# A change to a kernel

A Trainium2 kernel in raw Bass. Each change is traced through the code before it is run; then its result is given, and at the end why.

## The inputs

The reference program's inputs, by name, type and shape:

~~~text
x: float32 [10000, 512]
src: int32 [5000]
dst: int32 [5000]
edge_attr_64: float32 [5000, 64]
L0_gnn_W_e: float32 [64, 512]
L0_gnn_b_e: float32 [512]
L0_gnn_W1: float32 [512, 1024]
L0_gnn_b1: float32 [1024]
L0_gnn_g1: float32 [1024]
L0_gnn_beta1: float32 [1024]
L0_gnn_W2: float32 [1024, 512]
L0_gnn_b2: float32 [512]
L0_gnn_g2: float32 [512]
L0_gnn_beta2: float32 [512]
L0_gnn_eps: float32 []
L0_ffn_controller: float32 [512, 16, 4]
L0_ffn_f1: float32 [512, 16, 4, 32]
L0_ffn_f2: float32 [16, 4, 32, 512]
~~~

## The kernel

This version passes the check below. Parts that the changes do not touch are left out, as marked.

~~~python
import numpy as np
import concourse.bass as bass
from concourse import mybir
from contextlib import ExitStack
F32 = mybir.dt.float32
F32R = mybir.dt.float32r
I32 = mybir.dt.int32
ALU = mybir.AluOpType
ACT = mybir.ActivationFunctionType
AX = mybir.AxisListType
N, H = 10000, 512
E, ED = 5000, 64
P = 128
KH = H // P
F = 2 * H
KF = F // P
EPS = 1e-5
# ... lines 18 to 24 stand in the diff
CW = 500
NCH = N // CW
SUB = 4
RT = CW // SUB
GT = 16
NE, NS, FF = 16, 4, 32
ES = NE * NS
GB = P // GT
TB = 8
BW = TB * P
NB = -(-N // BW)
NT = -(-N // P)
TL = NT - (NB - 1) * TB
F2P = 4
QB = ES // GT
GH = GB // 2
SLOTS = 12
HP = P // 2
XB = 2
def wait_apart(eng, met, *waits):
    found = [(sem, value if isinstance(value, int) else eng.to_reg(value)) for sem, value in waits]
    eng.wait_ge(*met)
    for sem, value in found:
        eng.wait_ge(sem, value)
def edge_aggregate(nc, sem, psum, ident, x, src, dst, edge_attr, W_e, b_e, agg, W1, w1, vectors, vec, w2, first):
    with ExitStack() as ctx:
        def sb(name, shape, dt=F32):
            return ctx.enter_context(nc.sbuf_tensor(name, shape, dt))
        zeros = first["at"][0][:, :, :].rearrange("p j h -> p (j h)")
        web = sb("web", [ED + 1, H])
        before = sb("before", [P, EW * EP])
        trash, mhalf = sb("trash", [P, EW]), sb("mhalf_e", [P, EW])
        scol, dcol = sb("scol", [P, ET], I32), sb("dcol", [P, ET], I32)
        ea = sb("ea", [EP, ET, ED])
        dcolf, cnt = sb("dcolf", [P, ET]), sb("cnt", [P, ET])
# ... lines 60 to 70 stand in the diff
        wld, const = sem("edge_w_loaded"), sem("edge_const")
        zeroed = [sem(f"zeroed{i}") for i in range(ZQ)]
        vld, w1ld, w1h, w1l = sem("vectors_loaded"), sem("w1_loaded"), sem("w1_hi_done"), sem("w1_lo_done")
# ... lines 74 to 92 stand in the diff
                sp.wait_ge(const, 2)
                sp.dma_start(scol[0:EP, :], src.rearrange("(p i) -> p i", i=ET)).then_inc(lds, 16)
                sp.dma_start(dcol[0:EP, :], dst.rearrange("(p i) -> p i", i=ET)).then_inc(ldd, 16)
                attr = edge_attr.rearrange("(p i) d -> p i d", i=ET)
                for p0, p1 in ((0, EP // 16 * 16), (EP // 16 * 16, EP)):
                    sp.dma_start(ea[p0:p1, :, :], attr[p0:p1]).then_inc(lde, 16)
                sp.dma_start(web[0:ED, :], W_e).then_inc(wld, 16)
                sp.dma_start(web[ED:ED + 1, :], b_e.rearrange("(a n) -> a n", a=1)).then_inc(wld, 16)
                sp.wait_ge(zr, 1)
                for i, (c0, c1) in enumerate(pieces):
                    if i >= ZQ:
                        sp.wait_ge(zeroed[i % ZQ], 16 * (i // ZQ))
# ... lines 105 to 125 stand in the diff
                    act.wait_ge(tpr, w + 1)
# ... lines 127 to 141 stand in the diff
                    for t in window(w):
                        act.wait_ge(cpr, t + 1)
# ... lines 144 to 156 stand in the diff
                nc.gpsimd.iota(dcol[:, :].rearrange("p (w i) -> p w i", i=EW), pattern=[[0, EN], [P, EW]], base=N,
# ... lines 158 to 164 stand in the diff
                nc.gpsimd.memset(mhalf[:, :], -0.5).then_inc(const, 1)
                pool.wait_ge(const, 6)
                nc.gpsimd.memset(eaT[ED:ED + 1, :, :], 1.0).then_inc(const, 1)
# ... lines 168 to 181 stand in the diff
                    nc.gpsimd.tensor_tensor(rs[0:EP, a:b], ve[0:EP, a:b], mhalf[0:EP, :], ALU.pow).then_inc(rst, 1)
                def scatter(w):
                    pool.wait_ge(ix, w + 1)
                    if w >= 1:
                        pool.wait_ge(sca, 16 * EW * w)
                    for t in window(w):
                        pool.wait_ge(cbr, t + 1)
                        nc.gpsimd.indirect_dma_start(
# ... lines 190 to 207 stand in the diff
                                                ALU.pow).then_inc(first["rst"], 1)
            @block.vector
            def _(dve):
                nc.vector.memset(zeros[:, :], 0.0).then_inc(zr, 1)
                nc.vector.memset(comb[:, :, :], 0.0).then_inc(zr, 1)
                dve.wait_ge(ldd, 16)
                dve.wait_ge(const, CONST)
                nc.vector.tensor_copy(dcolf[:, :], dcol[:, :]).then_inc(dcf, 1)
                dve.wait_ge(dcf, 1)
                dve.wait_ge(zr, 2)
                def matches(w):
                    a, b = w * EW, (w + 1) * EW
                    dve.wait_ge(drp, w + 1)
                    if w >= 3:
# ... lines 222 to 280 stand in the diff
                dve.wait_ge(vld, 16 * len(vec))
                nc.vector.tensor_scalar_add(first["ope"][:, :], vec["eps"][:, :], 1.0).then_inc(first["opr"], 1)
                dve.wait_ge(first["opr"], 1)
                chunk_normalize(nc, dve, first, 0, 0)
            @block.tensor
            def _(pe):
                def turn(w):
                    if w >= 1:
                        pe.wait_ge(etr, w)
                    for t in window(w):
                        j = t % EW
                        last = nc.tensor.transpose(tp[0:ED, j * EP:(j + 1) * EP], ea[:, t, :], ident[0:EP, 0:EP])
                    last.then_inc(tpr, 1)
                def spread(w):
                    if w >= 1:
                        pe.wait_ge(sl, EW * w)
                    for t in window(w):
                        j = t % EW
                        last = nc.tensor.transpose(drow[0:EP, j * EP:(j + 1) * EP], dcolf[0:EP, t:t + 1].to_broadcast([EP, EP]),
                                                   ident[0:EP, 0:EP])
                    last.then_inc(drp, 1)
                def embed(w):
                    pe.wait_ge(etr, w + 1)
                    for t in window(w):
                        j = t % EW
                        if t >= EW:
                            pe.wait_ge(prr, t - EW + 1)
# ... lines 308 to 313 stand in the diff
                        if t >= 2:
                            pe.wait_ge(cbr, t - 1)
                        for i in range(j, EW):
                            s = (w % 2) * EW + i
                            pick = sel[w % 3][i][0:EP, j * EP:(j + 1) * EP]
                            nc.tensor.matmul(cps[t % 2][0:EP, :], pick, mhi[0:EP, s, :], start=(i == j), stop=False)
                            last = nc.tensor.matmul(cps[t % 2][0:EP, :], pick, mlo[0:EP, s, :], start=False,
                                                    stop=(i == EW - 1))
                        last.then_inc(cpr, 1)
                pe.wait_ge(dcf, 1)
                spread(0)
                pe.wait_ge(lde, 32)
                turn(0)
                pe.wait_ge(wld, 32)
                pe.wait_ge(const, CONST)
                spread(1)
                embed(0)
                for w in range(EN):
                    if w + 2 < EN:
                        spread(w + 2)
                    if w + 1 < EN:
# ... lines 335 to 340 stand in the diff
    for j in range(SUB):
        nc.vector.bn_stats(st[0:RT, j, :], xt[b][0:RT, j, :]).then_inc(first["bst"], 1)
    for j in range(SUB):
        wait_apart(dve, (first["ldx"][b], 32), (first["bst"], c * SUB + j + 1))
        nc.vector.bn_aggr(mv[0:RT, j, :], st[0:RT, j, :]).then_inc(first["bag"], 1)
    dve.wait_ge(first["bag"], c * SUB + SUB)
    nc.vector.tensor_scalar_add(ve[0:RT, :], mv[0:RT, :, 1], EPS).then_inc(first["vpe"], 1)
def chunk_normalize(nc, dve, first, c, b):
    xt, ht, mv, rs, rse = first["xt"], first["ht"], first["mv"], first["rs"], first["rse"]
    dve.wait_ge(first["rst"], c + 1)
    nc.vector.tensor_scalar(rse[0:RT, :], rs[0:RT, :], first["ope"][0:RT, 0:1], None, ALU.mult).then_inc(first["rsd"], 1)
    dve.wait_ge(first["rsd"], c + 1)
    if not (isinstance(c, int) and c < 1):
        dve.wait_ge(first["tpr"], c * KH)
    for j in range(SUB):
        nc.vector.tensor_scalar(ht[0:RT, j, :], xt[b][0:RT, j, :], mv[0:RT, j, 0:1], rse[0:RT, j:j + 1],
                                ALU.subtract, ALU.mult).then_inc(first["nrm"], 1)
def split_weight(dve, whole, hi, lo, hi_done, lo_done, k):
    nc_v = dve
    nc_v.tensor_copy(hi[:, k, :], whole[:, k, :]).then_inc(hi_done, 1)
    dve.wait_ge(hi_done, k + 1)
    nc_v.tensor_tensor(lo[:, k, :], whole[:, k, :], hi[:, k, :].bitcast(F32), ALU.subtract).then_inc(lo_done, 1)
# ... lines 363 to 371 left out
def gnn_up(nc, sem, psum, ident, mhalf, x, agg, w1, vec, h1T, stats1, W2, w2, first, norm):
    with ExitStack() as ctx:
        def sb(name, shape, dt=F32):
            return ctx.enter_context(nc.sbuf_tensor(name, shape, dt))
        whi, wlo = w1["hi"], w1["lo"]
        b1c = vec["b1"]
        xt, ht, ve, rs = first["xt"], first["ht"], first["ve"], first["rs"]
        at = first["at"]
        scratch = sb("table_scratch", [P, 1])
        hhi = [sb(f"hhi{i}", [P, KH, CW], F32R) for i in range(2)]
        hlo = [sb(f"hlo{i}", [P, KH, CW], F32R) for i in range(2)]
        h1o = [sb(f"h1o{i}", [P, KF, CW]) for i in range(2)]
        tb, mb = psum[0:KH], psum[4:8]
        w2ld, w2h, w2l = sem("w2_loaded"), sem("w2_hi_done"), sem("w2_lo_done")
        ldx = first["ldx"]
# ... lines 387 to 389 left out
        vpe, rst, nrm, tpr = first["vpe"], first["rst"], first["nrm"], first["tpr"]
# ... lines 391 to 393 left out
        def span(c):
            return bass.ds(c * CW, CW)
        def chunks(eng, body):
            body(1, 1)
            body(2, 0)
            with eng.Fori(1, (NCH - 2) // 2) as it:
# ... lines 400 to 404 left out
        with nc.Block() as block:
            @block.sync
            def _(sp):
                def load(c, b):
                    if not static(c, 2):
                        sp.wait_ge(hrd, (c - 1) * SUB)
                    for table, to, done in ((x, xt, ldx), (agg, at, lda)):
                        rows = table[span(c), :].rearrange("(j p) h -> p j h", p=RT)
                        for p0, p1 in ((0, RT // 16 * 16), (RT // 16 * 16, RT)):
                            sp.dma_start(to[b][p0:p1, :, :], rows[p0:p1]).then_inc(done[b], 16)
# ... lines 415 to 418 left out
                sp.dma_start(w2["whole"][:, :, :], W2.rearrange("(k p) n -> p k n", p=P)).then_inc(w2ld, 16)
# ... lines 420 to 437 left out
            def _(pool):
                def root(c, b):
                    pool.wait_ge(vpe, c + 1)
                    nc.gpsimd.tensor_tensor(rs[0:RT, :], ve[0:RT, :], mhalf[0:RT, 0:SUB], ALU.pow).then_inc(rst, 1)
                def body(c, b):
                    root(c, b)
                    if isinstance(c, int) and c <= 2:
                        half = range((c - 1) * KF // 2, c * KF // 2)
                        pool.wait_ge(w2ld, 16)
                        for k in half:
                            nc.gpsimd.tensor_copy(w2["hi"][:, k, :], w2["whole"][:, k, :]).then_inc(w2h, 1)
                        for k in half:
                            pool.wait_ge(w2h, k + 1)
                            nc.gpsimd.tensor_tensor(w2["lo"][:, k, :], w2["whole"][:, k, :],
                                                    w2["hi"][:, k, :].bitcast(F32), ALU.subtract).then_inc(w2l, 1)
# ... lines 453 to 456 left out
            def _(dve):
                def prepare(c, b):
                    if not static(c, 1):
                        chunk_statistics(nc, dve, first, c, b)
                        chunk_normalize(nc, dve, first, c, b)
                        dve.wait_ge(lda[b], c * 16 if b == 0 else (c - b) * 16 + 32)
                    for j in range(SUB):
                        if static(c, 1):
                            dve.wait_ge(first["ldj"][j], 32)
                        dve.wait_ge(nrm, c * SUB + j + 1)
                        nc.vector.tensor_tensor(ht[0:RT, j, :], ht[0:RT, j, :], at[b][0:RT, j, :], ALU.add).then_inc(hrd, 1)
                def low(c, b):
                    if not static(c, 2):
                        dve.wait_ge(mmr, (c - 1) * KF)
                    for k in range(KH):
                        dve.wait_ge(hir, c * KH + k + 1)
                        nc.vector.tensor_tensor(hlo[b][:, k, :], tb[k][:, 0:CW], hhi[b][:, k, :].bitcast(F32),
                                                ALU.subtract).then_inc(lor, 1)
                def stats(c, b, m0, m1):
                    for m in range(m0, m1):
                        dve.wait_ge(evr, c * KF + m + 1)
                        nc.vector.bn_stats(stats1[:, m, bass.ds(c * 6, 6)], h1o[b][:, m, :]).then_inc(str_, 1)
# ... lines 479 to 492 left out
            def _(act):
                def high(c, b):
                    if not static(c, 2):
                        act.wait_ge(mmr, (c - 1) * KF)
                    for k in range(KH):
                        act.wait_ge(tpr, c * KH + k + 1)
                        nc.scalar.activation(hhi[b][:, k, :], tb[k][:, 0:CW], ACT.Copy).then_inc(hir, 1)
                def evict(c, b, m0, m1):
# ... lines 501 to 506 left out
                    for m in range(m0, m1):
                        act.wait_ge(mmr, c * KF + m + 1)
                        nc.scalar.activation(h1o[b][:, m, :], mb[m % 4][:, 0:CW], ACT.Identity,
                                             bias=b1c[:, m:m + 1]).then_inc(evr, 1)
# ... lines 511 to 520 left out
            def _(pe):
                def turn(c, b):
                    if static(c, 1):
                        for j in range(SUB):
                            pe.wait_ge(hrd, j + 1)
                            for k in range(KH):
                                last = nc.tensor.transpose(tb[k][:, j * RT:(j + 1) * RT],
                                                           ht[0:RT, j, k * P:(k + 1) * P], ident[0:RT, 0:RT])
                                if j == SUB - 1:
                                    last.then_inc(tpr, 1)
                        return
                    pe.wait_ge(hrd, (c + 1) * SUB)
                    pe.wait_ge(lor, c * KH)
                    for k in range(KH):
                        for j in range(SUB):
                            last = nc.tensor.transpose(tb[k][:, j * RT:(j + 1) * RT], ht[0:RT, j, k * P:(k + 1) * P],
                                                       ident[0:RT, 0:RT])
                        last.then_inc(tpr, 1)
                def multiply(c, b, m0, m1):
                    if m0 == 0 and static(c, 1):
                        product_by_chunk(nc, [mb[m][:, 0:CW] for m in range(m0, m1)], whi, wlo, hhi[b], hlo[b], KH,
                                         lambda k: pe.wait_ge(lor, k + 1), mmr)
                        return
                    if m0 == 0:
                        pe.wait_ge(lor, (c + 1) * KH)
                    for m in range(m0, m1):
# ... lines 547 to 553 stand in the diff
                    turn(c, b)
                    multiply(c - 1, 1 - b, 4, KF)
                chunks(pe, body)
                multiply(NCH - 1, 1, 0, KF)
def keep_clock(nc, bank, ident, n):
    for _ in range(n):
        nc.tensor.matmul(bank[:, 0:P], ident[:, :], ident[:, :], start=True, stop=True)
def product_by_chunk(nc, outs, w_hi, w_lo, a_hi, a_lo, chunks, ready, done):
    for k in range(chunks):
        ready(k)
        for m, out in enumerate(outs):
            cols = slice(m * P, (m + 1) * P)
            nc.tensor.matmul(out, w_hi[:, k, cols], a_hi[:, k, :], start=(k == 0), stop=False)
            nc.tensor.matmul(out, w_hi[:, k, cols], a_lo[:, k, :], start=False, stop=False)
            last = nc.tensor.matmul(out, w_lo[:, k, cols], a_hi[:, k, :], start=False, stop=(k == chunks - 1))
# ... lines 569 to 572 left out
def norm_root(nc, pool, norm, mhalf):
    pool.wait_ge(norm["vpe"], 1)
    nc.gpsimd.tensor_tensor(norm["rs"][:, :], norm["ve"][:, :], mhalf[:, 0:norm["n"]], ALU.pow).then_inc(norm["rst"], 1)
def norm_finish(nc, dve, norm, gam, bet, n):
    mv, ve, rs, sc, sh = norm["mv"], norm["ve"], norm["rs"], norm["sc"], norm["sh"]
# ... lines 578 to 580 left out
    nc.vector.tensor_tensor(sc[:, :], gam[:, :], rs[:, :], ALU.mult).then_inc(norm["scr"], 1)
    dve.wait_ge(norm["scr"], 1)
    nc.vector.tensor_tensor(rs[:, :], mv[:, :, 0], sc[:, :], ALU.mult).then_inc(norm["tmr"], 1)
    dve.wait_ge(norm["tmr"], 1)
    nc.vector.tensor_tensor(sh[:, :], bet[:, :], rs[:, :], ALU.subtract).then_inc(norm["shr"], 1)
    dve.wait_ge(norm["shr"], 1)
def gnn_down(nc, sem, psum, ident, mhalf, h1T, vec, w2, h2T, stats2, norm, norm2, f1, f1s, wf1, h2first, ldh2):
    with ExitStack() as ctx:
        def sb(name, shape, dt=F32):
            return ctx.enter_context(nc.sbuf_tensor(name, shape, dt))
        whi, wlo = w2["hi"], w2["lo"]
        b2c, sc, sh = vec["b2"], norm["sc"], norm["sh"]
        h1 = [sb(f"h1in{i}", [P, KF, CW]) for i in range(2)]
        aw = sb("a_whole", [P, KF, CW])
        ahi = [sb(f"ahi{i}", [P, KF, CW], F32R) for i in range(2)]
        alo = [sb(f"alo{i}", [P, KF, CW], F32R) for i in range(2)]
        h2o = [sb(f"h2o{i}", [P, KH, CW]) for i in range(2)]
# ... lines 598 to 604 left out
        def span(c):
            return bass.ds(c * CW, CW)
        def static(c, least):
            return isinstance(c, int) and c < least
        def chunks(eng, body):
            body(0, 0)
            body(1, 1)
            with eng.Fori(1, NCH // 2) as it:
# ... lines 613 to 616 left out
        with nc.Block() as block:
# ... lines 618 to 650 left out
            def _(dve):
                def low(c, b):
                    if not static(c, 2):
                        dve.wait_ge(mmr, (c - 1) * KH)
                    for k in range(KF):
                        dve.wait_ge(hir, c * KF + k + 1)
                        nc.vector.tensor_tensor(alo[b][:, k, :], aw[:, k, :], ahi[b][:, k, :].bitcast(F32),
                                                ALU.subtract).then_inc(lor, 1)
                def stats(c, b, m0=0, m1=KH):
                    for m in range(m0, m1):
                        dve.wait_ge(evr, c * KH + m + 1)
                        nc.vector.bn_stats(stats2[:, m, bass.ds(c * 6, 6)], h2o[b][:, m, :]).then_inc(str_, 1)
# ... lines 663 to 676 left out
            def _(act):
                act.wait_ge(norm["shr"], 1)
                def nonlinear(c, b):
# ... lines 680 to 683 left out
                    for k in range(KF):
# ... lines 685 to 688 left out
                        nc.scalar.activation(aw[:, k, :], h1[b][:, k, :], ACT.Silu, bias=sh[:, k:k + 1],
                                             scale=sc[:, k:k + 1]).then_inc(awr, 1)
                        act.wait_ge(awr, c * KF + k + 1)
                        nc.scalar.activation(ahi[b][:, k, :], aw[:, k, :], ACT.Copy).then_inc(hir, 1)
                def evict(c, b):
# ... lines 694 to 696 left out
                    for m in range(KH):
                        act.wait_ge(mmr, c * KH + m + 1)
                        nc.scalar.activation(h2o[b][:, m, :], psum[(4 * b + m)][:, 0:CW], ACT.Identity,
                                             bias=b2c[:, m:m + 1]).then_inc(evr, 1)
# ... lines 701 to 710 left out
            def _(pe):
                def multiply(c, b):
                    if static(c, 1):
                        keep_clock(nc, psum[7], ident, 20)
                        product_by_chunk(nc, [psum[m][:, 0:CW] for m in range(KH)], whi, wlo, ahi[b], alo[b], KF,
# ... lines 716 to 718 left out
                    for m in range(KH):
                        if not static(c, 2):
                            pe.wait_ge(evr, (c - 2) * KH + m + 1)
                        product(nc, psum[4 * b + m][:, 0:CW], whi, wlo, ahi[b], alo[b], KF, m).then_inc(mmr, 1)
                chunks(pe, multiply)
def mixture(nc, sem, psum, ident, mhalf, x, h2T, x1d, seld, controller, f1s, f2, out, stats2, norm2, wf1, h2first, ldh):
    with ExitStack() as ctx:
        def sb(name, shape, dt=F32):
            return ctx.enter_context(nc.sbuf_tensor(name, shape, dt))
        f2s = sb("f2s", [P, NE, H])
# ... lines 729 to 734 left out
        x1 = [sb(f"x1_{i}", [P, H]) for i in range(XB)]
        st, mv = sb("st2", [P, 6]), sb("mvx", [P, 2])
        ve, rs = sb("vex", [P, 1]), sb("rsx", [P, 1])
        xn = [sb(f"xn2_{i}", [P, H]) for i in range(2)]
        xhi = [sb(f"xn2_hi{i}", [P, H], F32R) for i in range(2)]
        xlo = [sb(f"xn2_lo{i}", [P, H], F32R) for i in range(2)]
# ... lines 741 to 747 left out
        ihi = [sb(f"inter_hi{i}", [P, H], F32R) for i in range(QB)]
        ilo = [sb(f"inter_lo{i}", [P, H], F32R) for i in range(QB)]
        x1b = [sb(f"x1_back{i}", [P, H]) for i in range(2)]
# ... lines 751 to 768 left out
        bst, bag, vpe, rst = sem("x1_stats"), sem("x1_meanvar"), sem("x1_var_eps"), sem("x1_rstd")
# ... lines 770 to 784 left out
        def row(k, j):
            if k * TB + j >= (NB - 1) * TB:
                j += (k - (NB - 1)) * TB
                return N - TL * P + j * P
# ... lines 789 to 791 left out
        def blocks(eng, body):
# ... lines 793 to 811 left out
        def schedule(front, back):
# ... lines 813 to 835 left out
            for m in range(max(tiles(front), tiles(back))):
# ... lines 837 to 844 left out
                if behind:
                    yield "rows", m
# ... lines 847 to 963 left out
        with nc.Block() as block:
            @block.sync
            def _(sp):
# ... lines 967 to 969 left out
                def load_h(k, p):
# ... lines 971 to 974 left out
                    sp.dma_start(h2[p % 2][:, :, 0:width], h2T[:, :, bass.ds(row(k, 2 * p), width)].rearrange("m p n -> p m n"))\
                        .then_inc(ldh[p % 2], 16)
                def load_x(k, j):
# ... lines 978 to 980 left out
                    sp.dma_start(x1[t % XB][:, :], x[bass.ds(row(k, j), P), :]).then_inc(ldx[t % XB], 16)
                def store_x1(k, j):
                    t = k * TB + j
                    sp.wait_ge(x1r, t + 1)
                    sp.dma_start(x1d[bass.ds(t * P, P), :], x1[t % XB][:, :]).then_inc(x1s[t % XB], 16)
                def load_back(kb, j):
# ... lines 987 to 990 left out
                    sp.dma_start(x1b[j % 2][:, :], x1d[bass.ds(t * P, P), :]).then_inc(ldb[j % 2], 16)
                def store_selection(k, p):
# ... lines 993 to 999 left out
                    slot = q % (SLOTS // 2) * 2 * ES * GB * P
                    sp.dma_start(bass.AP(seld.tensor, slot, [[GB * P, n], [P + GT, GB], [1, GT]]),
# ... lines 1002 to 1009 left out
                def store_out(kb, j):
                    t = kb * TB + j
                    sp.wait_ge(otr, t + 1)
                    sp.dma_start(out[bass.ds(row(kb, j), P), :], x1b[j % 2][:, :]).then_inc(ots[j % 2], 16)
# ... lines 1014 to 1048 left out
            def _(pool):
# ... lines 1050 to 1053 left out
                def root(k, j):
                    t = k * TB + j
                    pool.wait_ge(vpe, t + 1)
                    nc.gpsimd.tensor_tensor(rs[:, :], ve[:, :], mhalf[:, 0:1], ALU.pow).then_inc(rst, 1)
                def split(k, j):
# ... lines 1059 to 1063 left out
                    nc.gpsimd.tensor_tensor(xlo[j % 2][:, :], xn[j % 2][:, :], xhi[j % 2][:, :].bitcast(F32),
                                            ALU.subtract).then_inc(xlr, 1)
                def body(k, kb):
                    for what, n in schedule(k, kb):
                        if what == "stats":
                            root(k, n)
# ... lines 1070 to 1076 left out
            def _(dve):
                def constants():
# ... lines 1079 to 1081 left out
                    nc.vector.tensor_copy(eye[:, :], ident[:, :]).then_inc(cstv, 1)
# ... lines 1083 to 1088 left out
                    nc.vector.tensor_scalar(mtg[:, :], gid[:, 0:GH], pqf[:, 0:1], None, ALU.is_equal).then_inc(cstv, 1)
                def new_tile(k, j):
# ... lines 1091 to 1093 left out
                    nc.vector.tensor_tensor(x1[t % XB][:, :], x1[t % XB][:, :], bA[:, :], ALU.add).then_inc(x1r, 1)
                def statistics(k, j):
                    t = k * TB + j
                    dve.wait_ge(x1r, t + 1)
                    nc.vector.bn_stats(st[:, :], x1[t % XB][:, :]).then_inc(bst, 1)
                    dve.wait_ge(bst, t + 1)
                    nc.vector.bn_aggr(mv[:, :], st[:, :]).then_inc(bag, 1)
                    dve.wait_ge(bag, t + 1)
                    nc.vector.tensor_scalar_add(ve[:, :], mv[:, 1:2], EPS).then_inc(vpe, 1)
                def normalize(k, j):
                    t = k * TB + j
                    dve.wait_ge(rst, t + 1)
                    if not static(t, 2):
                        dve.wait_ge(t2, t - 1)
                        dve.wait_ge(xlr, t - 1)
                    nc.vector.tensor_scalar(xn[t % 2][:, :], x1[t % XB][:, :], mv[:, 0:1], rs[:, 0:1],
                                            ALU.subtract, ALU.mult).then_inc(xnr, 1)
                def select(k, p):
# ... lines 1112 to 1116 left out
                    nc.vector.tensor_tensor(lg3, bL[0:n, :].rearrange("p (g t) -> p g t", t=GT),
                                            tie[0:n, :].unsqueeze(1).to_broadcast([n, GB, GT]), ALU.add).then_inc(lgr, 1)
# ... lines 1119 to 1124 left out
                    nc.vector.tensor_tensor(pn[q % 2][0:n, :].rearrange("p (g t) -> p g t", t=GT), lg3,
                                            mx[0:n, :].unsqueeze(2).to_broadcast([n, GB, GT]), ALU.is_equal).then_inc(pnr, 1)
                def spread(k, p):
# ... lines 1128 to 1131 left out
                    nc.vector.tensor_tensor(pbd[:, 0:n, :, :].rearrange("p a e g -> p (a e) g"),
                                            bP[:, 0:n * ES].unsqueeze(2).to_broadcast([P, n * ES, GH]),
                                            mtg[:, :].unsqueeze(1).to_broadcast([P, n * ES, GH]), ALU.mult).then_inc(pbr, 1)
# ... lines 1135 to 1140 left out
                def inter_low(kb, u):
# ... lines 1142 to 1145 left out
                    nc.vector.tensor_tensor(ilo[b][:, :], bI[b][:, :], ihi[b][:, :].bitcast(F32),
                                            ALU.subtract).then_inc(ilr, 1)
                def result(kb, j):
# ... lines 1149 to 1151 left out
                    nc.vector.tensor_tensor(x1b[j % 2][:, :], bF[:, :], x1b[j % 2][:, :], ALU.add).then_inc(otr, 1)
# ... lines 1153 to 1185 left out
            def _(act):
                act.wait_ge(norm2["shr"], 1)
                def nonlinear(k, p, c0, c1):
# ... lines 1189 to 1191 left out
                    for c in range(c0, c1):
                        nc.scalar.activation(h2[p % 2][:, c, 0:width], h2[p % 2][:, c, 0:width], ACT.Silu, bias=sh[:, c:c + 1],
                                             scale=sc[:, c:c + 1]).then_inc(gr, 1)
                def to_yT(k, kb, j, c, r):
                    t = k * TB + j
                    act.wait_ge(yp, t * KH + c + r + 1)
                    nc.scalar.activation(yT[:, c:c + 2, :, j * GB + r * GH:j * GB + (r + 1) * GH],
                                         bank_pairs(kb, j)[c // 2][r][:, :].rearrange("p (c e g) -> p c e g", c=2, g=GH), ACT.Copy).then_inc(yr, 1)
                def body(k, kb):
                    for what, n in schedule(k, kb):
# ... lines 1202 to 1210 left out
                        if what == "unit":
# ... lines 1212 to 1215 left out
                            nc.scalar.activation(ihi[b][:, :], bI[b][:, :], ACT.Copy).then_inc(ihr, 1)
                        if what == "turn_x":
# ... lines 1218 to 1221 left out
                            nc.scalar.activation(xT[:, n % 2, :, :], bB[:, :].rearrange("p (k n) -> p k n", n=P),
                                                 ACT.Copy).then_inc(xTr, 1)
                        if what == "inner":
# ... lines 1225 to 1227 left out
                            for s in range(1, NS, 2):
                                relu(nc.scalar.activation, n[1], s, ACT.Relu).then_inc(ina, 1)
                blocks(act, body)
            @block.tensor
            def _(pe):
# ... lines 1233 to 1266 left out
                def sums(k, kb, j):
# ... lines 1268 to 1275 left out
                    for h, pair in enumerate(bank_pairs(kb, j)):
# ... lines 1277 to 1281 left out
                        for c in (2 * h, 2 * h + 1):
                            for part in (xhi, xlo):
                                for r in range(2):
                                    rows = slice(r * HP, (r + 1) * HP)
# ... lines 1286 to 1367 left out
def gnn_mixture(nc, x, src, dst, edge_attr, W_e, b_e, W1, b1, g1, beta1, W2, b2, g2, beta2, eps,
                controller, f1, f2, out):
    agg = nc.dram_tensor("aggregate", [N + TRASH, H], F32, kind="Internal").ap()
# ... lines 1371 to 1374 left out
    with ExitStack() as ctx:
        psum = [ctx.enter_context(nc.psum_tensor(f"bank{i}", [P, 512], F32)) for i in range(8)]
        ident = ctx.enter_context(nc.sbuf_tensor("ident", [P, P], F32))
        mhalf = ctx.enter_context(nc.sbuf_tensor("mhalf", [P, KF], F32))
        stats2 = ctx.enter_context(nc.sbuf_tensor("stats2", [P, KH, NCH * 6], F32))
        def sem(name):
            return ctx.enter_context(nc.semaphore(name))
# ... lines 1382 to 1385 left out
        with nc.Block() as block:
            @block.gpsimd
            def _(pool):
                nc.gpsimd.memset(ident[:, :], 0.0).then_inc(identity, 1)
# ... lines 1390 to 1398 left out
        def split_buffers(ctx, name, chunks, width):
            return {part: ctx.enter_context(nc.sbuf_tensor(f"{name}_{part}", [P, chunks, width], F32R))
                    for part in ("hi", "lo")}
        def norm_buffers(ctx, name, n):
# ... lines 1403 to 1406 left out
            part["scr"], part["tmr"], part["shr"] = sem(f"{name}_scale"), sem(f"{name}_mean_scaled"), sem(f"{name}_shift")
            return part
        def first_buffers(ctx, wide):
            def sb(name, shape):
                return ctx.enter_context(nc.sbuf_tensor(name, shape, F32))
            xt0, ht, xt1, at1 = [wide[:, i, :].rearrange("p (j h) -> p j h", j=SUB) for i in range(4)]
            part = {"xt": [xt0, xt1], "at": [sb("at0", [P, SUB, H]), at1], "ht": ht,
                    "comb": wide[:, 2:4, :].rearrange("p a (t h) -> p (a t) h", h=H), "st": sb("st", [P, SUB, 6]), "mv": sb("mv", [P, SUB, 2]),
                    "ope": sb("one_plus_eps", [P, 1])}
# ... lines 1416 to 1418 left out
            part["ldj"] = [sem(f"agg_first_loaded{j}") for j in range(SUB)]
            part["bst"], part["bag"], part["vpe"] = sem("xstats"), sem("xmeanvar"), sem("xvar_eps")
# ... lines 1421 to 1428 left out
        with nc.sbuf_tensor("stats1", [P, KF, NCH * 6], F32) as stats1, ExitStack() as second:
            norm1 = norm_buffers(second, "norm1", KF)
            w2 = split_buffers(second, "w2", KF, H)
            with ExitStack() as first:
                w1 = split_buffers(first, "w1", KH, F)
                whole = first.enter_context(nc.sbuf_tensor("weight_whole", [P, KH * F], F32))
# ... lines 1435 to 1437 left out
                edge_aggregate(nc, sem, psum, ident, x, src, dst, edge_attr, W_e, b_e, agg, W1, w1, vectors, vec, w2, chunk)
                gnn_up(nc, sem, psum, ident, mhalf, x, agg, w1, vec, h1T, stats1, W2, w2, chunk, norm1)
            gnn_down(nc, sem, psum, ident, mhalf, h1T, vec, w2, h2T, stats2, norm1, norm2, f1, f1s, wf1, h2first, ldh)
        mixture(nc, sem, psum, ident, mhalf, x, h2T, x1d, seld, controller, f1s, f2, out, stats2, norm2, wf1, h2first, ldh)
# ... lines 1442 to 1459 left out
~~~

## The check

Each version is built for the chip and then run in the instruction-level simulator with its race detector on. The run must end, and the outputs must be finite and agree with the reference within bounds. A version can fail by a data race, a semaphore race, a deadlock, NaN or inf, wrong values, a read of memory that it has not written, or a refusal by the build. The simulator fills memory that was never written with NaN and refuses most reads of bytes that still belong to an earlier tile.

## Change 1, to the kernel above

~~~diff
--- before.py
+++ after.py
@@ -18,7 +18,9 @@
 EP, ET = 125, 40
 EW = 4
 EN = ET // EW
-XW = 4
+XW = 6
+GW = 3
+IDLE = 16
 ZQ = 3
 ZC = 2048
 TRASH = EW * P
@@ -60,11 +62,11 @@
         away, gone = sb("away", [P, ET]), sb("gone", [P, ET])
         idx = sb("idx", [P, ET], I32)
         eaT = sb("eaT", [ED + 1, 2, EW * EP])
-        xg = sb("xg", [P, XW * EW, H])
+        xg = sb("xg", [P, (XW - 2) * EW, H])
+        groups = [xg[:, w * EW:(w + 1) * EW, :] for w in range(XW - 2)] + [first["xt"][0], first["ht"]]
         st, mv = sb("est", [P, ET, 6]), sb("emv", [P, ET, 2])
         ve, rs, nb = sb("eve", [P, ET]), sb("ers", [P, ET]), sb("enb", [P, ET])
         sel = [[sb(f"sel{i}_{j}", [P, (j + 1) * EP], F32R) for j in range(EW)] for i in range(3)]
-        scr = [sb(f"scr{j}", [P, (j + 1) * EP]) for j in range(EW)]
         comb = first["comb"]
         mhi, mlo = w2["hi"], w2["lo"]
         tp, drow, emb, cps = psum[0], psum[1], psum[2:6], psum[6:8]
@@ -74,19 +76,25 @@
         lds, ldd, lde = sem("src_loaded"), sem("dst_loaded"), sem("attr_loaded")
         gat = [sem(f"rows_gathered{i}") for i in range(XW)]
         sca = sem("rows_added")
-        zr, dcf, drp, sl, ct = sem("zeros_ready"), sem("dstf"), sem("dst_row_psum"), sem("sel_ready"), sem("cnt_ready")
+        zr, dcf, drp, sl = sem("zeros_ready"), sem("dstf"), sem("dst_row_psum"), sem("sel_ready")
         aw, gn, ix = sem("away_ready"), sem("gone_ready"), sem("idx_ready")
+        nmr = sem("normalized")
         bst, bag, vpe, rst, nbr = sem("estats"), sem("emeanvar"), sem("evar_eps"), sem("erstd"), sem("emean_rstd")
-        prr, msr, mhr, mlr = sem("pre_ready"), sem("msg_ready"), sem("msg_hi_ready"), sem("msg_lo_ready")
+        prr, mhr, mlr = sem("pre_ready"), sem("msg_hi_ready"), sem("msg_lo_ready")
         tpr, etr, emr, cpr, cbr = sem("ea_transposed"), sem("eaT_ready"), sem("emb_ready"), sem("comb_psum"), sem("comb_ready")
         CONST = 8
-        flat = agg.rearrange("a b -> (a b)").rearrange("(p c) -> p c", p=P)
+        flat = agg[0:N, :].rearrange("a b -> (a b)").rearrange("(p c) -> p c", p=P)
         cols = flat.shape[1]
         pieces = [(c, min(c + ZC, cols)) for c in range(0, cols, ZC)]
         def window(w):
             return range(w * EW, (w + 1) * EW)
-        def slot(t):
-            return t % (XW * EW)
+        def rows_of(t):
+            return groups[t // EW % XW][:, t % EW, :]
+        def load_sums(eng, start):
+            rows = agg[0:CW, :].rearrange("(j p) h -> p j h", p=RT)
+            for j in range(start, SUB, 2):
+                for p0, p1 in ((0, RT // 16 * 16), (RT // 16 * 16, RT)):
+                    eng.dma_start(first["at"][0][p0:p1, j, :], rows[p0:p1, j, :]).then_inc(first["ldj"][j], 16)
         with nc.Block() as block:
             @block.sync
             def _(sp):
@@ -105,21 +113,22 @@
                     sp.dma_start(flat[:, c0:c1], zeros[:, 0:c1 - c0]).then_inc(zeroed[i % ZQ], 16)
                 for i in range(ZQ):
                     sp.wait_ge(zeroed[i], 16 * len(pieces[i::ZQ]))
-                sp.dma_start(w1["whole"][:, :, :], W1.rearrange("(k p) n -> p k n", p=P)).then_inc(w1ld, 16)
                 with nc.allow_non_contiguous_dma(reason="vectors by channel"):
                     for name in ("b1", "g1", "beta1", "b2", "g2", "beta2"):
                         sp.dma_start(vec[name][:, :], vectors[name].rearrange("(m p) -> p m", p=P)).then_inc(vld, 16)
                 sp.dma_start(vec["eps"][:, :], vectors["eps"].rearrange("(a n) -> a n", a=1).to_broadcast([P, 1]))\
                     .then_inc(vld, 16)
                 rows = x[0:CW, :].rearrange("(j p) h -> p j h", p=RT)
+                sp.wait_ge(sca, 16 * EW * 3)
+                sp.wait_ge(mlr, EW * (XW - 1))
                 for p0, p1 in ((0, RT // 16 * 16), (RT // 16 * 16, RT)):
                     sp.dma_start(first["xt"][0][p0:p1, :, :], rows[p0:p1]).then_inc(first["ldx"][0], 16)
+                for k in range(KH):
+                    sp.wait_ge(sca, 16 * EW * (k + 4))
+                    sp.dma_start(w1["whole"][:, k, :], W1[k * P:(k + 1) * P, :]).then_inc(w1ld, 16)
                 sp.wait_ge(vld, 16 * len(vec))
                 sp.wait_ge(sca, 16 * ET)
-                rows = agg[0:CW, :].rearrange("(j p) h -> p j h", p=RT)
-                for j in range(SUB):
-                    for p0, p1 in ((0, RT // 16 * 16), (RT // 16 * 16, RT)):
-                        sp.dma_start(first["at"][0][p0:p1, j, :], rows[p0:p1, j, :]).then_inc(first["ldj"][j], 16)
+                load_sums(sp, 0)
             @block.scalar
             def _(act):
                 def attributes(w):
@@ -127,15 +136,17 @@
                     if w >= 2:
                         act.wait_ge(emr, EW * (w - 1))
                     nc.scalar.activation(eaT[0:ED, w % 2, :], tp[0:ED, 0:EW * EP], ACT.Copy).then_inc(etr, 1)
+                def normalize(w):
+                    act.wait_ge(nbr, w + 1)
+                    for t in window(w):
+                        nc.scalar.activation(rows_of(t)[0:EP, :], rows_of(t)[0:EP, :], ACT.Identity, bias=nb[0:EP, t:t + 1],
+                                             scale=rs[0:EP, t:t + 1]).then_inc(nmr, 1)
                 def messages(w):
                     for t in window(w):
-                        s = slot(t)
                         act.wait_ge(prr, t + 1)
-                        nc.scalar.activation(xg[0:EP, s, :], xg[0:EP, s, :], ACT.Relu, bias=nb[0:EP, t:t + 1]).then_inc(msr, 1)
-                        act.wait_ge(msr, t + 1)
                         if w >= 2:
                             act.wait_ge(cpr, EW * (w - 1))
-                        nc.scalar.activation(mhi[0:EP, t % (2 * EW), :], xg[0:EP, s, :], ACT.Copy).then_inc(mhr, 1)
+                        nc.scalar.activation(mhi[0:EP, t % (2 * EW), :], rows_of(t)[0:EP, :], ACT.Relu).then_inc(mhr, 1)
                 def collect(w):
                     if w >= 2:
                         act.wait_ge(sca, 16 * EW * (w - 1))
@@ -144,13 +155,23 @@
                         nc.scalar.activation(comb[0:EP, t % (2 * EW), :], cps[t % 2][0:EP, :], ACT.Copy).then_inc(cbr, 1)
                 act.wait_ge(const, CONST)
                 attributes(0)
+                normalize(0)
                 for w in range(EN):
-                    if w >= 1:
+                    late = w >= EN - 2
+                    if w >= 1 and not late:
                         collect(w - 1)
-                    if w + 1 < EN:
+                    if w + 1 < EN and not late:
                         attributes(w + 1)
                     messages(w)
+                    if late:
+                        collect(w - 1)
+                    if w + 1 < EN and late:
+                        attributes(w + 1)
+                    if w + 1 < EN:
+                        normalize(w + 1)
                 collect(EN - 1)
+                act.wait_ge(sca, 16 * ET)
+                load_sums(nc.scalar, 1)
             @block.gpsimd
             def _(pool):
                 nc.gpsimd.memset(scol[:, :], 0).then_inc(const, 1)
@@ -158,7 +179,7 @@
                                channel_multiplier=1).then_inc(const, 1)
                 nc.gpsimd.memset(before[:, :], 1.0).then_inc(const, 1)
                 pool.wait_ge(const, 3)
-                nc.gpsimd.affine_select(out=before[:, :], in_=before[:, :], compare_op=ALU.is_gt, fill=0.0,
+                nc.gpsimd.affine_select(out=before[:, :], in_=before[:, :], compare_op=ALU.is_ge, fill=0.0,
                                         base=(EW - 1) * EP, pattern=[[-1, EW * EP]], channel_multiplier=1).then_inc(const, 1)
                 nc.gpsimd.iota(trash[:, :], pattern=[[P, EW]], base=N, channel_multiplier=1,
                                allow_small_or_imprecise_dtypes=True).then_inc(const, 1)
@@ -168,14 +189,14 @@
                 pool.wait_ge(const, 7)
                 nc.gpsimd.memset(cnt[:, :], 0.0).then_inc(const, 1)
                 pool.wait_ge(const, CONST)
-                def gather(w):
+                def gather(t):
+                    w = t // EW
                     if w >= XW:
                         pool.wait_ge(mhr, EW * (w - XW + 1))
                         pool.wait_ge(mlr, EW * (w - XW + 1))
-                    for t in window(w):
-                        nc.gpsimd.indirect_dma_start(
-                            out=xg[:, slot(t), :], out_offset=None, in_=x, in_offset=bass.IndirectOffsetOnAxis(
-                                ap=scol[:, t:t + 1], axis=0)).then_inc(gat[w % XW], 16)
+                    nc.gpsimd.indirect_dma_start(
+                        out=rows_of(t), out_offset=None, in_=x, in_offset=bass.IndirectOffsetOnAxis(
+                            ap=scol[:, t:t + 1], axis=0)).then_inc(gat[w % XW], 16)
                 def root(w):
                     a, b = w * EW, (w + 1) * EW
                     pool.wait_ge(vpe, w + 1)
@@ -190,18 +211,18 @@
                             out=agg, out_offset=bass.IndirectOffsetOnAxis(ap=idx[:, t:t + 1], axis=0),
                             in_=comb[:, t % (2 * EW), :], in_offset=None, compute_op=ALU.add).then_inc(sca, 16)
                 pool.wait_ge(lds, 16)
-                for w in range(XW):
-                    gather(w)
-                for w in range(XW - 1):
+                for t in range(XW * EW):
+                    gather(t)
+                for w in range(4):
                     root(w)
                 for i in range(ZQ):
                     pool.wait_ge(zeroed[i], 16 * len(pieces[i::ZQ]))
                 for w in range(EN):
                     scatter(w)
-                    if w + XW < EN:
-                        gather(w + XW)
-                    if w + XW - 1 < EN:
-                        root(w + XW - 1)
+                    for t in range(XW * EW + GW * w, min(XW * EW + GW * (w + 1), ET)):
+                        gather(t)
+                    if w >= 1 and w + 3 < EN:
+                        root(w + 3)
                     if w == EN - 2:
                         pool.wait_ge(first["vpe"], 1)
                         nc.gpsimd.tensor_tensor(first["rs"][0:RT, :], first["ve"][0:RT, :], mhalf[0:RT, 0:SUB],
@@ -222,59 +243,61 @@
                         dve.wait_ge(cpr, EW * (w - 2))
                     for t in window(w):
                         i = t % EW
-                        nc.vector.tensor_scalar(sel[w % 3][i][0:EP, :], drow[0:EP, 0:(i + 1) * EP],
-                                                dcolf[0:EP, t:t + 1], None, ALU.is_equal).then_inc(sl, 1)
+                        nc.vector.scalar_tensor_tensor(
+                            out=sel[w % 3][i][0:EP, :], in0=drow[0:EP, 0:(i + 1) * EP], scalar=dcolf[0:EP, t:t + 1],
+                            in1=before[0:EP, (EW - 1 - i) * EP:EW * EP], op0=ALU.is_equal, op1=ALU.mult,
+                            accum_out=cnt[0:EP, t:t + 1]).then_inc(sl, 1)
                     nc.vector.tensor_tensor(away[:, a:b], trash[:, :], dcolf[:, a:b], ALU.subtract).then_inc(aw, 1)
-                    for t in window(w):
-                        i = t % EW
-                        dve.wait_ge(sl, t + 1)
-                        nc.vector.tensor_tensor_reduce(out=scr[i][0:EP, :], in0=sel[w % 3][i][0:EP, :].bitcast(F32),
-                                                       in1=before[0:EP, (EW - 1 - i) * EP:EW * EP], scale=1.0, scalar=0.0,
-                                                       op0=ALU.mult, op1=ALU.max, accum_out=cnt[0:EP, t:t + 1]).then_inc(ct, 1)
                     dve.wait_ge(aw, w + 1)
-                    dve.wait_ge(ct, b)
-                    nc.vector.tensor_tensor(gone[:, a:b], away[:, a:b], cnt[:, a:b], ALU.mult).then_inc(gn, 1)
+                    dve.wait_ge(sl, b)
+                    nc.vector.scalar_tensor_tensor(out=gone[:, a:b], in0=cnt[:, a:b], scalar=1.5, in1=away[:, a:b],
+                                                   op0=ALU.is_gt, op1=ALU.mult).then_inc(gn, 1)
                     dve.wait_ge(gn, w + 1)
                     nc.vector.tensor_tensor(idx[:, a:b], gone[:, a:b], dcolf[:, a:b], ALU.add).then_inc(ix, 1)
                 def statistics(w):
                     a, b = w * EW, (w + 1) * EW
                     dve.wait_ge(gat[w % XW], 16 * EW * (w // XW + 1))
                     for t in window(w):
-                        nc.vector.bn_stats(st[0:EP, t, :], xg[0:EP, slot(t), :]).then_inc(bst, 1)
+                        nc.vector.bn_stats(st[0:EP, t, :], rows_of(t)[0:EP, :]).then_inc(bst, 1)
                     for t in window(w):
                         dve.wait_ge(bst, t + 1)
                         nc.vector.bn_aggr(mv[0:EP, t, :], st[0:EP, t, :]).then_inc(bag, 1)
                     dve.wait_ge(bag, b)
                     nc.vector.tensor_scalar_add(ve[0:EP, a:b], mv[0:EP, a:b, 1], EPS).then_inc(vpe, 1)
-                def combine(w):
+                def bias(w):
                     a, b = w * EW, (w + 1) * EW
                     dve.wait_ge(rst, w + 1)
                     nc.vector.scalar_tensor_tensor(out=nb[0:EP, a:b], in0=mv[0:EP, a:b, 0], scalar=-1.0, in1=rs[0:EP, a:b],
                                                    op0=ALU.mult, op1=ALU.mult).then_inc(nbr, 1)
-                    dve.wait_ge(nbr, w + 1)
+                def combine(w):
                     for t in window(w):
                         dve.wait_ge(emr, t + 1)
-                        nc.vector.scalar_tensor_tensor(out=xg[0:EP, slot(t), :], in0=xg[0:EP, slot(t), :],
-                                                       scalar=rs[0:EP, t:t + 1], in1=emb[t % EW][0:EP, :],
-                                                       op0=ALU.mult, op1=ALU.add).then_inc(prr, 1)
+                        dve.wait_ge(nmr, t + 1)
+                        nc.vector.tensor_tensor(rows_of(t)[0:EP, :], rows_of(t)[0:EP, :], emb[t % EW][0:EP, :], ALU.add)\
+                            .then_inc(prr, 1)
                     if w >= 2:
                         dve.wait_ge(cpr, EW * (w - 1))
                     for t in window(w):
                         dve.wait_ge(mhr, t + 1)
-                        nc.vector.tensor_tensor(mlo[0:EP, t % (2 * EW), :], xg[0:EP, slot(t), :],
-                                                mhi[0:EP, t % (2 * EW), :].bitcast(F32), ALU.subtract).then_inc(mlr, 1)
+                        nc.vector.scalar_tensor_tensor(out=mlo[0:EP, t % (2 * EW), :], in0=rows_of(t)[0:EP, :], scalar=0.0,
+                                                       in1=mhi[0:EP, t % (2 * EW), :].bitcast(F32), op0=ALU.max,
+                                                       op1=ALU.subtract).then_inc(mlr, 1)
                 matches(0)
                 matches(1)
                 statistics(0)
+                bias(0)
                 statistics(1)
+                bias(1)
                 for w in range(EN):
                     combine(w)
+                    if 2 <= w + 1 < EN:
+                        bias(w + 1)
                     if w + 2 < EN:
                         statistics(w + 2)
                         matches(w + 2)
                     if w == EN - 2:
                         chunk_statistics(nc, dve, first, 0, 0)
-                dve.wait_ge(w1ld, 16)
+                dve.wait_ge(w1ld, 16 * KH)
                 for k in range(KH):
                     split_weight(nc.vector, w1["whole"], w1["hi"], w1["lo"], w1h, w1l, k)
                 dve.wait_ge(w1l, KH)
@@ -308,6 +331,9 @@
                         nc.tensor.matmul(emb[t % EW][0:EP, :], eaT[:, w % 2, j * EP:(j + 1) * EP], web[:, :],
                                          start=True, stop=True).then_inc(emr, 1)
                 def add_up(w):
+                    if w >= 1:
+                        pe.wait_ge(cbr, w * EW - 1)
+                    keep_clock(nc, cps[0], ident, IDLE)
                     pe.wait_ge(mlr, EW * (w + 1))
                     for t in window(w):
                         j = t % EW
@@ -335,6 +361,9 @@
                         turn(w + 1)
                         embed(w + 1)
                     add_up(w)
+                keep_clock(nc, tp, ident, 12)
+                pe.wait_ge(sca, 16 * (ET - EW))
+                keep_clock(nc, tp, ident, 60)
 def chunk_statistics(nc, dve, first, c, b):
     xt, st, mv, ve = first["xt"], first["st"], first["mv"], first["ve"]
     dve.wait_ge(first["ldx"][b], (c - b) * 16 + 32)
@@ -547,7 +576,6 @@
                         if not (static(c, 1) and m < 4):
                             pe.wait_ge(evr, c * KF + m - 3)
                         product(nc, mb[m % 4][:, 0:CW], whi, wlo, hhi[b], hlo[b], KH, m).then_inc(mmr, 1)
-                keep_clock(nc, mb[3], ident, 16)
                 turn(0, 0)
                 def body(c, b):
                     multiply(c - 1, 1 - b, 0, 4)
~~~

### Trace

1. Hunks, in order.
- Constants: XW 4→6, new GW=3 and IDLE=16.
- Buffers: xg keeps 16 rows. `groups` adds `first["xt"][0]` and `first["ht"]`. The `scr` buffers go.
- Semaphores: ct and msr go, nmr is new. `flat` covers only `agg[0:N]`. `rows_of` and `load_sums` are new.
- SP: the x load waits on sca and mlr, W1 is loaded in four pieces, and the sums loads are halved.
- ACT: `normalize` is new, Relu writes mhi directly, the last two trips are reordered, and ACT loads sums 1 and 3.
- Pool: `before` uses is_ge, gathers go by tile, and roots are moved.
- DVE: the match is fused with its mask and count, `bias` is split out, the add is plain, and mlo takes a max.
- PE: idle matmuls on cps[0] (psum[6]) and tp (psum[0]). The gnn_up warm-up goes.

2. Space. xg is `(XW - 2) * EW` = 16 rows, as before. The scr tiles release (125+250+375+500)*4 = 5000 bytes. Nothing large is added.

3. Slots. EN = 10. Groups 0..3 hold windows 0..3 and 6..9, group 4 (xt0) holds only window 4, and group 5 (ht) only window 5. Each is `[P, SUB, H]` with SUB = EW = 4, so `t % EW` fits. comb is `wide[:, 2:4]`, which is disjoint from `wide[:, 0]` and `wide[:, 1]`.
Does the x load overwrite window 4 too early? `sp.wait_ge(mlr, EW * (XW - 1))` is 20, so tiles 16..19 have had their last read. Each mlo also waited for `mhr, t + 1`, which covers ACT. ht is next written by chunk_normalize on DVE, after DVE has waited for mhr of tiles 20..23 and for many later semaphores. Both close.

4. Gathers. The first loop issues t = 0..23. Then trip 0 issues 24..26, trip 1 27..29, trip 2 30..32, trip 3 33..35, trip 4 36..38 and trip 5 39. Trip 6 is range(42, 40), empty. All 40 are issued once. t=24 waits for mhr and mlr 4, t=32 for 12 and t=36 for 16. Each is met by the preceding scatter, which needs cbr beyond that count.
gat[0] takes 64 from window 0 and 64 from window 6. The second set starts only after mlr 4, hence after statistics(0) passed its wait for 64. No wait can mix increments.

5. Can Pool and DVE lock each other? root(3) runs before scatter(0) and needs statistics(3), in DVE trip 1. That needs combine(1), ACT messages(1) and collect(0). Collects 0 and 1 wait on no scatter, so it proceeds.
root(4) after scatter(1) needs statistics(4) in DVE trip 2. bias(4) is in trip 3. root(7) after scatter(4) needs statistics(7) in trip 5, whose gathers 28..31 ended in Pool trip 2. statistics(9) in DVE trip 7 needs gather 39, after scatter(5), which needs cbr 24, complete in ACT trip 6. root(9) follows scatter(6). No cycle.

6. ACT order. normalize(2) ends trip 1 and waits for nbr 3. bias(2) follows combine(1), whose mhr comes from messages(1), before that normalize.
The late trips: in PE trip 7, add_up(7) at t=30 needs cbr 29, from collect(7), placed after messages(8). messages(8) needs combine(8), whose embed(8) was issued before add_up(7) and whose normalize(8) ended ACT trip 7. DVE reaches combine(8) after matches(9), which needs cpr 28 and spread(9); both exist.
embed(9) needs attributes(9), after collect(7), which is fed by add_up(7). add_up(8) at t=34 needs collect(8) after messages(9), and embed(9) precedes add_up(8). collect(7) waits for sca 384, six windows, and collect(8) for 448. Both are reachable.

7. Idle matmuls. For w≥1, PE waits for `cbr, w * EW - 1`. For w=5 that is 19, so t=18, the last even tile, has been copied out of cps[0]. ACT may still read t=19 from cps[1], another bank. The real group then begins with start=True, so the idle data is overwritten. tp's last reader is attributes(9), and embed(9) waited for etr 10. No bank conflict.

8. Matching. The mask is i*125 + p - c ≥ 0, so it keeps the edge itself and earlier ones. For i > j it is always true. For i = j, destination column c receives rows p ≥ c. A first occurrence loses nothing, since all its equals come later. Later occurrences go to trash.
With a summed accumulator, cnt is 1 plus the earlier matches, and `1.5` with is_gt separates duplicates. That the fused instruction's accumulator sums is assumed; the Trainium skill does not name its reduction. Operands: drow is the one PSUM tensor, and before and the pointer scalar are SBUF at partition 0. `dve.wait_ge(sl, b)` covers the counts before `gone`. Rows 125..127 keep cnt 0 from the memset, so idx keeps its iota trash row.

9. Arithmetic. Identity gives x*rs + nb, the add brings emb, ACT's Relu gives mhi, and max(x,0) - mhi gives mlo: the old sum, split the same way. nmr orders ACT's in-place write before DVE's read, and nbr orders statistics and rs before ACT.

10. Loads. sca waits are multiples of 64, and each scatter window waits for all earlier ones, so 192, 256..448, 576 and 640 are exact. w1ld is waited for at 64, all four pieces. ldj[j] gets 32 from one engine. at[0] as the zero source has been read before the first scatter, since Pool waits for all zeroed counts. SP issues x before it waits for sca 448, so chunk_statistics cannot stall.

11. Trash. `flat` is now 10000*512/128 = 40000 columns, 20 pieces. Rows N..N+511 are never zeroed. Does anything read them? Every scatter accumulates partitions 125..127 and the duplicates there, so the accumulating DMA does read unwritten DRAM, and the trash stays NaN if DRAM is filled too. Later reads of agg cover `agg[0:CW]` and `span(c)`, c < NCH, rows below 10000. The kept rows are zeroed first, and NaN in a trash row cannot spread to another row. The outputs stay finite. Only a check on the accumulate's own destination read would stop it, and that is not settled by the printed lines.

12. Weighing. Waits, slots, banks and arithmetic close. The riskiest new access is the accumulate onto unzeroed trash rows, whose values reach no later instruction because of `span(c)` and `agg[0:CW]`. If the simulator objects there, the failure would be NaN on the way or an unwritten read. The forecast leans narrowly to a pass.

Verdict before the run: it passes the check (chance of passing: 57 in 100).

### Result

The version passed the check. It also gave the right result on a Trainium2 chip.

## Why change 1 passed

A near version failed with a semaphore race:

~~~text
SemaphoreRace: PE (I-2004) waits for semaphore $148 rows_added >= 592, which can be met by Pool (I-776) (incremented it to 528), Pool (I-780) (incremented it to 544), Pool (I-784) (incremented it to 560), Pool (I-788) (incremented it to 576), Pool (I-796) (incremented it to 592) and also by Pool (I-776) (incremented it to 528), Pool (I-780) (incremented it to 544), Pool (I-784) (incremented it to 560), Pool (I-788) (incremented it to 576), Pool (I-808) (incremented it to 640): on hardware the wait may pass after either.
~~~

From that version to this one:

~~~diff
--- before.py
+++ after.py
@@ -362,7 +362,7 @@
                         embed(w + 1)
                     add_up(w)
-                keep_clock(nc, tp, ident, 40)
-                pe.wait_ge(sca, 16 * (ET - EW + 1))
-                keep_clock(nc, tp, ident, 24)
+                keep_clock(nc, tp, ident, 12)
+                pe.wait_ge(sca, 16 * (ET - EW))
+                keep_clock(nc, tp, ident, 60)
 def chunk_statistics(nc, dve, first, c, b):
     xt, st, mv, ve = first["xt"], first["st"], first["mv"], first["ve"]
~~~

The easiest place to break was the new wait on the scatter semaphore at the end of PE's edge code. Scatters in one window are issued without waits on each other, and all add to `sca`. The kernel waits only between windows: `pool.wait_ge(sca, 16 * EW * w)`.

For w=9 that is 576, reached only when all 36 earlier scatters have landed. PE now waits for `16 * (ET - EW)` = 16*36 = 576, so no scatter of the last window can help meet it.

The near version waited for `16 * (ET - EW + 1)` = 592, inside the last window. The message names Pool I-796 (to 592) or I-808 (to 640) as able to complete it, beside the same four that reach 576. The Trainium skill's DMA page gives the chip's reason: a DMA's up to 16 engines finish independently, so increments of DMAs in flight can fill one shared count.

The other waits on `sca` are also whole windows: SP's 192, 256 to 448 and 640, ACT's 64 to 512 in `collect` and 640 before its loads, and Pool's own 64 to 576, all multiples of 64. In the near version the wait only separated idle matmuls on `tp`, whose results nobody reads, so wrong values there are unlikely; the near version on a chip is not run.

The trace in hindsight. Step 10 decided it: "`sca` waits are multiples of 64, and each scatter window waits for all earlier ones", which is the boundary the near version crossed. Step 4 is false in "needs cbr beyond that count": scatter(0) needs cbr 4 and t=24 needs 4; scatter(2) needs 12 and t=32 needs 12. Equal is enough, since add_up waits for mlr of the window first. Step 8 assumed that the fused accumulator sums; the right result in both runs supports it. Step 11's doubt about adding onto unzeroed trash rows is settled for the simulator by its pass, and the chip also gave the right result.

To carry over. When a wait is added on a semaphore shared by several DMAs in flight, check that each increment it does not count is ordered after the wait or after the increments it counts, as when the issuer itself waits for that count before it issues more.
